# A change to a kernel

A Trainium2 kernel in raw Bass. Each change is traced through the code before it is run; then its result is given, and at the end why.

## The inputs

The reference program's inputs, by name, type and shape:

~~~text
x: float32 [3125, 128]
src: int32 [53125]
dst: int32 [53125]
edge_type_16: int32 [53125]
edge_type_32: int32 [53125]
L0_gnn_self_weight: float32 [128, 128]
L0_gnn_bases: float32 [2, 128, 128]
L0_gnn_base_weights: float32 [16, 2]
L1_gnn_basis: float32 [2, 4, 128, 128]
L1_gnn_comp: float32 [2, 32, 4]
L1_gnn_loop_w: float32 [2, 128, 128]
L1_gnn_bias: float32 [2, 128]
L2_gnn_W: float32 [128, 128]
L2_gnn_b: float32 [128]
L3_gnn_Wq: float32 [128, 128]
L3_gnn_bq: float32 [128]
L3_gnn_Wk: float32 [128, 128]
L3_gnn_bk: float32 [128]
L3_gnn_Wv: float32 [128, 128]
L3_gnn_bv: float32 [128]
~~~

## The kernel

This version passes the check below. Parts that the changes do not touch are left out, as marked.

~~~python
import math
from contextlib import ExitStack
import concourse.bass as bass
from concourse import mybir
F32 = mybir.dt.float32
BF16 = mybir.dt.bfloat16
F16 = mybir.dt.float16
I32 = mybir.dt.int32
ALU = mybir.AluOpType
ACT = mybir.ActivationFunctionType
AX_X = mybir.AxisListType.X
P = 128
N = 3125
E = 53125
D = 128
NT = 25
NP = NT * P
EC = 416
EP = EC * P
R16, R32 = 16, 32
NCO = 10
HEADS, HD = 8, 16
GR = 2
NG = EC // GR
# ... lines 25 to 31 stand in the diff
CSTEP = 8
NSTEP = EC // CSTEP
LEAD = 12
LOADS = 32
HALF = NG // 2
RING = 512
SLAB = RING + W
HI_CUT = (0, 13, NT)
KEYS = NT * W
OHS = 4
PAIRS = (NT + 1) // 2
ZLAG = 12
# ... lines 44 to 49 stand in the diff
NQ = EC // QC
WA = 40
QR = 3
NSW = 164
KRING = 64
KQ = KRING // QC
QRING = 8
OR = 3
AGA = BMAX + WA
# ... lines 59 to 75 left out
DENSE_NO = {}
for n, (slot, t, j) in enumerate(DENSE):
    DENSE_AT.setdefault(slot, []).append((n, t, j))
    DENSE_NO[t, j] = n
# ... lines 80 to 86 left out
C_ONE = C_EPS + 1
# ... lines 88 to 92 left out
C_W = C_ROOM + NG
# ... lines 94 to 125 left out
def program(nc, a, out):
    ctx = ExitStack()
    def sb(name, shape, dt=F32):
        return ctx.enter_context(nc.sbuf_tensor(name, shape, dt))
    def dram(name, shape, dt=F32):
        return nc.dram_tensor(name, shape, dt).ap()
    with ctx:
        d = {
            "h": dram("h_d", [4 * NP, D]),
            "A": dram("A_d", [NT, P, NP], BF16),
            "q": dram("q_d", [NP + WA, QR * D], BF16),
            "kv": dram("kv_d", [NP, 2 * D]),
        }
        con = sb("con", [P, C_W])
        dst_s = sb("dst_s", [P, EC], I32)
# ... lines 141 to 152 stand in the diff
        self.n, self.table, self.places, self.kind, self.nb, self.f0 = n, table, places, kind, nb, f0
        self.weights, self.self_term, self.bias = weights, self_term, bias
        self.x_in, self.x_out, self.end = x_in, x_out, end
def tables(shared):
    pen = shared[:, 0:T_ROW].rearrange("p (k e) -> p k e", k=KB)
    pen_r = shared[0:1, T_ROW:T_FUT].rearrange("p (k b c) -> p k b c", k=KB, b=2)
# ... lines 159 to 165 stand in the diff
        return ctx.enter_context(nc.psum_tensor(name, shape, F32))
    def sem(name):
        return ctx.enter_context(nc.semaphore(name))
    ident = con[:, C_ID:C_ID + P]
    ones_row = con[0:1, C_ONE:C_ONE + P]
    iota = con[:, C_I:C_I + W]
# ... lines 172 to 176 left out
    w_qkv = sb("w_qkv", [P, 3 * D])
    b_rows = sb("b_rows", [1, 6 * D])
    wrel = sb("wrel", [P, 2 * NCO])
    wsplit = sb("wsplit", [P, 3, 2 * NCO], BF16)
# ... lines 181 to 187 stand in the diff
    rel = sb("rel", [P, EC])
    idx2 = sb("idx2", [P, EC], I32)
    lo_f = sb("lo_f", [P, EC])
    key_f = sb("key_f", [P, EC])
    iota_h = sb("iota_h", [P, KEYS], F16)
    itc = sb("itc", [P, 1])
    now = sb("now", [P, 8])
# ... lines 195 to 201 stand in the diff
    xt_s = sb("xt_s", [P, 2, D])
    y = sb("y", [P, 2, D])
    act_o = sb("act_o", [P, 2, D])
    act_r = sb("act_r", [P, 2, D])
    bn6 = sb("bn6", [P, 2, 6])
    mv = sb("mv", [P, 2, 2])
# ... lines 208 to 214 stand in the diff
    span4 = sb("span4", [P, 2, NQ], I32)
    late4 = sb("late4", [P, NQ])
    work = sb("work", [P, NT * SLAB // 2 + OHS * (KEYS + P) // 2])
    coef = shared[:, 0:EC * NCO].rearrange("p (c f) -> p c f", f=NCO)
    pen, pen_r, pen_f, tab = tables(shared)
    w_1 = NT * SLAB // 2
    w_2 = w_1 + OHS * KEYS // 2
    slab = work[:, 0:w_1].bitcast(BF16).rearrange("p (t n) -> p t n", t=NT)
    keys = work[:, w_1:w_2].bitcast(BF16).rearrange("p (c n) -> p c n", c=OHS)
    lows = work[:, w_2:w_2 + OHS * P // 2].bitcast(BF16).rearrange("p (c n) -> p c n", c=OHS)
    A_s = work[:, 0:AB * NP // 2].bitcast(BF16).rearrange("p (b n) -> p b n", b=AB)
    aggT = work[:, AB * NP // 2:AB * NP // 2 + NP]
    typ = H[0:NSTEP].rearrange("p t d -> p (t d)")[:, 0:4 * 512].bitcast(I32).rearrange("p (f e) -> p f e", f=4)
# ... lines 228 to 240 stand in the diff
        "p (k e) -> p k e", k=2)
    pick = agg[0:NSTEP, 3, 0:NSTEP // 4 * P]
    dT = G[:].rearrange("p c d -> p (c d)")[:, 0:KB * (P + 2)].bitcast(I32).rearrange("p (k e) -> p k e", k=KB)
    ends = agg[0:1, 0, 0:2 * (EC + 1)].bitcast(I32).rearrange("p (b c) -> p b c", b=2)
    eq_r = agg[0:1, 1, 0:2 * EC].rearrange("p (b c) -> p b c", b=2)
    eq_f = agg[0:1, 1, 2 * EC:2 * EC + KB]
    bends = agg[:, 2, 0:2 * KB].bitcast(I32).rearrange("p (b k) -> p b k", b=2)
    p_g = psum("p_g", [P, PB, 512])
    p_xt = psum("p_xt", [P, 512])
    p_o = psum("p_o", [P, 512])
    p_d = psum("p_d", [P, 3, 512])
    p_a = p_d[:, 0]
    X_C = P
    s_idx, s_dst, s_typ, s_con, s_ww, s_b = (sem(f"s_{k}") for k in ("idx", "dst", "typ", "con", "ww", "b"))
# ... lines 255 to 260 stand in the diff
    s_it = sem("s_it")
    s_keep, s_xin = sem("s_keep"), sem("s_xin")
    s_S, s_mm, s_added = sem("s_S"), sem("s_mm"), sem("s_added")
# ... lines 264 to 270 stand in the diff
    s_dm, s_da = sem("s_dm"), sem("s_da")
    s_tab = sem("s_tab")
# ... lines 273 to 280 stand in the diff
    Z, M1, GOF, PAS, SHIFT, KEEP = (now[:, k:k + 1] for k in range(6))
    END = NG + 20
    L = [
        Layer(0, a["x"], idx, "res", 2, 0, [w_bases[:, b, :] for b in range(2)], w_self[:], None, XA, XA, END),
        Layer(1, d["h"][0:NP, :], idx, "tanh", 4, 2, [w_basis[:, 0, b, :] for b in range(4)], w_loop[:, 0, :],
              b_rows[:, 0:D], XA, H, END),
        Layer(2, d["h"], idx2, "tanh_res", 4, 6, [w_basis[:, 1, b, :] for b in range(4)], w_loop[:, 1, :],
              b_rows[:, D:2 * D], H, XA, NG + 30),
# ... lines 289 to 301 left out
    def pair_place(p):
        first = 2 * P * p
        width = min(2 * P, NP - first)
# ... lines 305 to 308 left out
        eng.wait_ge(s_go, eng.snap(turn, min_val=1, max_val=1000))
        eng.nop(nofuse=True)
    def passes(eng, count, turn, body):
        with eng.Fori(0, count):
            body()
            pass_end(eng, turn)
    def loops(eng):
        eng.wait_ge(s_np, 7)
        return eng.value_load(np_i[0:1, 0:1], min_val=1, max_val=200)
# ... lines 318 to 321 left out
    with block:
        @block.sync
        def _(sp):
# ... lines 325 to 338 left out
            npass = loops(sp)
# ... lines 340 to 368 left out
            def last_body():
# ... lines 370 to 372 left out
                sp.wait_ge(s_it, 7)
                res_at = sp.value_load(offs_i[0:1, 0:1], min_val=0, max_val=2 * NP)
                out_at = sp.value_load(offs_i[0:1, 1:2], min_val=2 * NP, max_val=3 * NP)
                before = d["h"][bass.ds(res_at, NP), :]
                for t in range(NT):
                    sp.dma_start(XA[:, t, :], before[t * P:(t + 1) * P, :]).then_inc(s_xin, 16)
                region = d["h"][bass.ds(out_at, NP), :]
                for t in range(NT):
                    store_rows(l, t, region)
                    if t + AB < NT:
                        load_counts(t + AB)
                sp.wait_ge(s_st, 16 * NT)
            def post_body():
                for t in range(NT):
                    rows = slice(t * P, (t + 1) * P)
# ... lines 388 to 403 stand in the diff
            pass_end(sp, turn)
        @block.gpsimd
# ... lines 406 to 412 stand in the diff
                    pool.wait_ge(s_it, 4)
                for c in range(EC):
                    g = c // GR
                    if g >= GP and c % (4 * GR) == 0:
                        pool.wait_ge(s_mm, g - GP + 4)
                    pool.indirect_dma_start(G[:, c % GRING, :], None, l.table,
                                            bass.IndirectOffsetOnAxis(ap=l.places[:, c:c + 1], axis=0)
                                            ).then_inc(s_arr[g % GP], 16)
            def post_body():
# ... lines 422 to 424 left out
                for c in range(CB):
                    first = 0 if c < CB - 1 else 2
                    runs = a["flat"][first:EP + first].rearrange("(k x) -> k x", x=CB * P)
                    pool.dma_start(dT[c * HEADS:(c + 1) * HEADS],
                                   runs[:, c * P - first:(c + 1) * P + 2 - first].partition_broadcast(HEADS)
# ... lines 430 to 437 stand in the diff
        @block.tensor
        def _(pe):
            turn = pe.alloc_register("turn_pe")
            pe.reg_mov(turn, 0)
            pe.wait_ge(s_con, 16)
            pe.wait_ge(s_ww, 16 * 7)
            npass = loops(pe)
# ... lines 445 to 450 left out
            def coef_sum(s, turned):
# ... lines 452 to 456 left out
                for j in range(4):
                    for k in range(3):
                        last = pe.matmul(p_xt[:, X_C + j * 2 * NCO:X_C + (j + 1) * 2 * NCO],
                                         oht[:, s % 2, j * P:(j + 1) * P], wsplit[:, k, :], start=(k == 0), stop=(k == 2))
                last.then_inc(s_cmm, 1)
            def sums(l, g, landed):
                width = l.nb * W
# ... lines 464 to 467 left out
                for k in range(GR):
                    c = g * GR + k
                    last = pe.matmul(p_g[:, g % PB, 0:width], G[:, c % GRING, :], S[:, c % (SRING * GR), 0:width],
                                     start=(k == 0), stop=(k == GR - 1))
                last.then_inc(s_mm, 1)
            def counts(b, half):
# ... lines 474 to 477 left out
                for k in range(GR):
                    slot = (b * GR + k) % OHS
                    last = pe.matmul(p_d[:, 1 + half, 0:(hi - lo) * W], lows[:, slot, :], keys[:, slot, lo * W:hi * W],
# ... lines 481 to 490 left out
            def product(l, t):
                pe.wait_ge(s_added, READY[t])
                pe.wait_ge(s_xtc, t + 1)
                if t > 0:
                    pe.wait_ge({"res": s_y, "tanh": s_done, "tanh_res": s_tanh}[l.kind], t)
                rows = slice(t * P, (t + 1) * P)
                for b in range(l.nb):
                    pe.matmul(p_o[:, 0:D], agg[:, b, rows], l.weights[b], start=(b == 0), stop=False)
                last = pe.matmul(p_o[:, 0:D], xt_s[:, t % 2, :], l.self_term, start=False, stop=(l.bias is None))
                if l.bias is not None:
                    last = pe.matmul(p_o[:, 0:D], ones_row, l.bias, start=False, stop=True)
                last.then_inc(s_o, 1)
            def dense(n, t, j):
                cols = slice(j * DB, min((j + 1) * DB, NP))
                width = cols.stop - cols.start
                if j == 0:
                    pe.wait_ge(s_q[4], t + 1)
                    pe.wait_ge(s_A[t % AB], 16 * (t // AB + 1))
# ... lines 509 to 515 stand in the diff
                here = pe.snap(turn, min_val=0, max_val=1000)
                landed = [here * (16 * GR * len(range(k, NG, GP))) for k in (0, GP - 1)]
                if l.n == 2:
                    pe.wait_ge(s_it, 19)
                coefs = turned = 0
                for i in range(-LEAD, l.end):
# ... lines 522 to 529 left out
                    if l.n < 2 and 0 <= i - 2 < NG:
# ... lines 531 to 535 left out
                        product(l, t)
                    if l.n == 2:
                        for n, t, j in DENSE_AT.get(i, []):
                            dense(n, t, j)
# ... lines 540 to 547 stand in the diff
                    pe.wait_ge(s_xtc, t - 1)
                pe.transpose((p_xt, p_o)[t % 2][:, 0:D], XA[:, t, :], ident).then_inc(s_xtr, 1)
            def qkv(t):
# ... lines 551 to 558 stand in the diff
                    if i < NT:
                        last_product(i)
                    if 0 <= i - 2 < NT:
                        last_transposed(i - 2)
                    if 0 <= i - 3 < NT:
                        qkv(i - 3)
            passes(pe, npass, turn, lambda: sums_body(L[0]))
            passes(pe, npass, turn, lambda: sums_body(L[1]))
            passes(pe, iterations(pe), turn, lambda: sums_body(L[2]))
# ... lines 568 to 570 left out
        def _(act):
            act.dma_start(con[:], a["con"]).then_inc(s_con, 16)
# ... lines 573 to 578 left out
            npass = loops(act)
            def coef_out(s):
                act.wait_ge(s_cmm, s + 1)
                act.activation(coef[:, s * CSTEP:(s + 1) * CSTEP, :].rearrange("p c f -> p (c f)"),
                               p_xt[:, X_C:X_C + CSTEP * NCO], ACT.Copy).then_inc(s_cf, 1)
            def copy_transposed(t, used):
# ... lines 585 to 587 left out
                act.activation(xt_s[:, t % 2, :], p_xt[:, 0:D], ACT.Copy).then_inc(s_xtc, 1)
            def tanh(l, t):
                act.wait_ge(s_o, t + 1)
                if l.kind == "tanh":
                    act.activation(l.x_out[:, t, :], p_o[:, 0:D], ACT.Tanh).then_inc(s_done, 1)
                else:
# ... lines 594 to 596 left out
                    act.activation(act_r[:, t % 2, :], p_o[:, 0:D], ACT.Relu, scale=Z).then_inc(s_tanh, 1)
            def deviation(t):
# ... lines 599 to 601 left out
                act.activation(std[:, t % 2, :], mv[:, t % 2, 1:2], ACT.Sqrt, bias=con[:, C_EPS:C_EPS + 1],
                               scale=1.0).then_inc(s_std, 1)
            def last_copy(t):
                act.wait_ge(s_xtr, t + 1)
                if t >= 2:
                    act.wait_ge(s_qkv, t - 1)
                act.activation(xt_s[:, t % 2, :], (p_xt, p_o)[t % 2][:, 0:D], ACT.Copy).then_inc(s_xtc, 1)
            def qkv_out(t):
# ... lines 610 to 617 stand in the diff
                    act.activation(agg[:].rearrange("p b n -> p (b n)"), agg[:].rearrange("p b n -> p (b n)"), ACT.Copy,
                                   scale=KEEP).then_inc(s_keep, 1)
                for i in range(-LEAD, l.end):
                    if l.n == 0 and (s := step_at(i + 7)) is not None:
                        coef_out(s)
                    if (t := tile_at(i + 1)) is not None:
                        copy_transposed(t, s_o)
                    if l.kind != "res" and (t := tile_at(i - 4)) is not None:
                        tanh(l, t)
# ... lines 627 to 637 stand in the diff
            passes(act, npass, turn, lambda: sums_body(L[1]))
            passes(act, iterations(act), turn, lambda: sums_body(L[2]))
            post_body()
# ... lines 641 to 646 stand in the diff
            dve.tensor_tensor(span_r[:, 0], last_b, base_b[:], ALU.subtract).then_inc(s_prep, 1)
            dve.wait_ge(s_prep, 2)
            dve.tensor_scalar(span_r[:, 1], span_r[:, 0], 683.0, None, ALU.mult).then_inc(s_np, 1)
            dve.wait_ge(s_con, 16)
            dve.tensor_tensor(late_r, base_b[:], con[:, C_LIM:C_LIM + NG], ALU.is_lt).then_inc(s_np, 1)
            dve.wait_ge(s_np, 2)
            dve.tensor_scalar(span_r[:, 0], span_r[:, 1], 14, None, ALU.logical_shift_right).then_inc(s_np, 1)
            dve.tensor_reduce(npf[:, N_LATE:N_LATE + 1], late_r, AX_X, ALU.max).then_inc(s_np, 1)
            dve.wait_ge(s_np, 4)
            dve.tensor_reduce(npf[:, N_SPAN:N_SPAN + 1], span_r[:, 0], AX_X, ALU.max).then_inc(s_np, 1)
            dve.wait_ge(s_np, 5)
            dve.scalar_tensor_tensor(npass_f, npf[:, N_LATE:N_LATE + 1], 1.0, npf[:, N_SPAN:N_SPAN + 1], ALU.add,
                                     ALU.add).then_inc(s_np, 1)
            dve.wait_ge(s_np, 6)
            dve.tensor_copy(np_i[:, 0:1], npf[0:1, N_NP:N_NP + 1]).then_inc(s_np, 1)
            dve.wait_ge(s_np, 7)
            npass = dve.value_load(np_i[0:1, 0:1], min_val=1, max_val=200)
# ... lines 664 to 670 left out
            dve.tensor_tensor(wrest[:, 0], wrel[:], wsplit[:, 0, :], ALU.subtract).then_inc(s_b, 1)
# ... lines 672 to 674 left out
            dve.tensor_tensor(wrest[:, 1], wrest[:, 0], wsplit[:, 1, :], ALU.subtract).then_inc(s_b, 1)
# ... lines 676 to 678 left out
            dve.tensor_tensor(full_r, base_b[:], con[:, C_ROOM:C_ROOM + NG], ALU.is_gt).then_inc(s_fl, 1)
            dve.tensor_tensor(runs_r, firsts[:, 0:EC], lasts[:, 1:EC + 1], ALU.is_equal).then_inc(s_fl, 1)
            dve.tensor_scalar(neg_f, npass_f, -1.0, None, ALU.mult)
            dve.memset(itc[:], 0.0)
            dve.wait_ge(s_fl, 2)
            dve.tensor_reduce(npf[:, N_FULL:N_FULL + 1], full_r, AX_X, ALU.max).then_inc(s_fl, 1)
            dve.tensor_reduce(npf[:, N_RUNS:N_RUNS + 1], runs_r, AX_X, ALU.max).then_inc(s_fl, 1)
            dve.wait_ge(s_fl, 4)
            dve.tensor_tensor(npf[:, N_NF:N_NF + 1], npf[:, N_FULL:N_FULL + 1], npf[:, N_RUNS:N_RUNS + 1],
                              ALU.max).then_inc(s_fl, 1)
            dve.wait_ge(s_fl, 5)
            dve.scalar_tensor_tensor(f_no, npass_f, 1.0, npf[:, N_NF:N_NF + 1], ALU.is_gt, ALU.max).then_inc(s_fl, 1)
            dve.wait_ge(s_fl, 6)
# ... lines 692 to 707 stand in the diff
            dve.tensor_tensor(span4[:, 0], last4[:], base4[:], ALU.subtract).then_inc(s_n4, 1)
            dve.tensor_tensor(late4[:], base4[:], con[:, C_LIM4:C_LIM4 + NQ], ALU.is_lt).then_inc(s_n4, 1)
            dve.wait_ge(s_n4, 2)
            dve.tensor_scalar(span4[:, 1], span4[:, 0], 410.0, None, ALU.mult).then_inc(s_n4, 1)
            dve.tensor_reduce(n_f[:, 0:1], late4[:], AX_X, ALU.max).then_inc(s_n4, 1)
            dve.wait_ge(s_n4, 4)
            dve.tensor_scalar(span4[:, 0], span4[:, 1], 14, None, ALU.logical_shift_right).then_inc(s_n4, 1)
            dve.wait_ge(s_n4, 5)
            dve.tensor_reduce(n_f[:, 1:2], span4[:, 0], AX_X, ALU.max).then_inc(s_n4, 1)
            dve.wait_ge(s_n4, 6)
            dve.scalar_tensor_tensor(n_w, n_f[:, 0:1], 1.0, n_f[:, 1:2], ALU.add, ALU.add).then_inc(s_n4, 1)
            dve.wait_ge(s_n4, 7)
            dve.tensor_scalar(n_f[:, 3:4], n_w, 1.0, None, ALU.is_gt).then_inc(s_n4, 1)
            dve.wait_ge(s_n4, 8)
            dve.scalar_tensor_tensor(n_f[:, 3:4], n_f[:, 3:4], 1.0, n_w, ALU.add, ALU.mult).then_inc(s_n4, 1)
            dve.wait_ge(s_n4, 9)
            dve.tensor_copy(ns_i[:], n_f[0:1, 3:4]).then_inc(s_n4, 1)
            dve.tensor_scalar(later, sweeps, n_w, None, ALU.is_ge).then_inc(s_tb, 1)
            dve.tensor_scalar(width, sweeps, float(WA), None, ALU.mult).then_inc(s_tb, 1)
            dve.wait_ge(s_tb, 2)
            dve.tensor_scalar(back, later, n_w, -float(WA), ALU.mult, ALU.mult).then_inc(s_tb, 1)
# ... lines 729 to 743 left out
            def factors(l, g):
# ... lines 745 to 750 left out
                for k in range(GR):
                    c = c0 + k
                    last = dve.scalar_tensor_tensor(S[:, slot + k, 0:l.nb * W].rearrange("p (b w) -> p b w", w=W),
# ... lines 754 to 804 left out
            def residual(l, t):
                if t == 0:
                    dve.wait_ge(s_xin, 16 if l.n == 0 else 16 * NT)
                if l.kind == "tanh_res":
# ... lines 809 to 812 left out
                    dve.tensor_tensor(y[:, t % 2, :], y[:, t % 2, :], act_r[:, t % 2, :], ALU.add).then_inc(s_y, 1)
                else:
                    dve.wait_ge(s_o, t + 1)
                    dve.tensor_tensor(y[:, t % 2, :], p_o[:, 0:D], XA[:, t, :], ALU.add).then_inc(s_y, 1)
# ... lines 817 to 819 left out
            def moments(t):
                dve.wait_ge(s_bs, t + 1)
                if t >= 2:
                    dve.wait_ge(s_done, t - 1)
                dve.bn_aggr(mv[:, t % 2, :], bn6[:, t % 2, :]).then_inc(s_ba, 1)
            def inverse(t):
                dve.wait_ge(s_std, t + 1)
                dve.reciprocal(rstd[:, t % 2, :], std[:, t % 2, :]).then_inc(s_rs, 1)
            def normalise(t):
                dve.wait_ge(s_rs, t + 1)
# ... lines 830 to 836 stand in the diff
                    return
                dve.wait_ge(s_q[step - 1], t + 1)
                if step == 1:
                    ins = dve.tensor_tensor(r[:, 0], values, row[:, 0, :], ALU.subtract)
                elif step == 2:
                    ins = dve.tensor_copy(row[:, 1, :], r[:, 0])
                elif step == 3:
                    ins = dve.tensor_tensor(r[:, 1], r[:, 0], row[:, 1, :], ALU.subtract)
                else:
                    ins = dve.tensor_copy(row[:, 2, :], r[:, 1])
                ins.then_inc(s_q[step], 1)
            def dense_add(n, t, j):
                cols = slice(j * DB, min((j + 1) * DB, NP))
                width = cols.stop - cols.start
                dve.wait_ge(s_dm, n + 1)
                if t == 0:
                    dve.tensor_copy(aggT[:, cols], p_d[:, n % 3, 0:width]).then_inc(s_da, 1)
                    return
                dve.wait_ge(s_da, DENSE_NO[t - 1, j] + 1)
                dve.tensor_tensor(aggT[:, cols], aggT[:, cols], p_d[:, n % 3, 0:width], ALU.add).then_inc(s_da, 1)
            def iteration_start():
                dve.tensor_scalar(Z, itc[:], npass_f, None, ALU.is_ge).then_inc(s_it, 1)
                dve.tensor_scalar(M1, itc[:], npass_f, None, ALU.is_lt).then_inc(s_it, 1)
                dve.wait_ge(s_it, 2)
# ... lines 861 to 884 left out
            def sums_body(l):
                for i in range(-LEAD, l.end):
# ... lines 887 to 907 left out
                        if (t := tile_at(i - 9)) is not None:
                            normalise(t)
                    if l.n == 2:
                        for n, t, j in DENSE_AT.get(i - 1, []):
# ... lines 912 to 924 stand in the diff
                dve.tensor_tensor(eq_r, ends[:, :, 0:EC], ends[:, :, 1:EC + 1], ALU.is_equal).then_inc(s_tab, 1)
                dve.tensor_tensor(eq_f, ends[:, 1, 0:EC:CB], ends[:, 1, CB:EC + 1:CB], ALU.is_equal).then_inc(s_tab, 1)
                dve.tensor_tensor(cont[:], bends[:, 0], bends[:, 1], ALU.is_equal).then_inc(s_tab, 1)
                dve.wait_ge(s_tab, 4)
                dve.tensor_scalar(pen_r[:, :, 0, 1:CB + 1], eq_r[:, 0].rearrange("p (k c) -> p k c", c=CB), -1.0, -LOW,
                                  ALU.add, ALU.mult).then_inc(s_tab, 1)
                dve.tensor_scalar(pen_r[:, :, 1, 0:CB], eq_r[:, 1].rearrange("p (k c) -> p k c", c=CB), -1.0, -LOW,
                                  ALU.add, ALU.mult).then_inc(s_tab, 1)
                dve.tensor_scalar(pen_f[:, :, 0:KB], bc(eq_f, 1, HEADS), -1.0, -LOW, ALU.add, ALU.mult).then_inc(s_tab, 1)
            def chunk_tables():
# ... lines 935 to 937 left out
                dve.tensor_scalar(pen, pen, -1.0, -LOW, ALU.add, ALU.mult).then_inc(s_tab, 1)
                dve.wait_ge(s_tab, 9)
            def last_front(t):
                dve.wait_ge(s_o, t + 1)
                if t >= 2:
                    dve.wait_ge(s_done, t - 1)
# ... lines 944 to 979 stand in the diff
                        chunk_tables()
            def pass_close():
                dve.reg_add(turn, turn, 1)
                dve.wait_ge(s_end, dve.snap(turn, min_val=1, max_val=1000) * 4)
                dve.nop(nofuse=True)
                dve.sem_clear(per_pass)
                dve.sem_inc(s_go, 1)
# ... lines 987 to 994 stand in the diff
                    dve.wait_ge(s_bad, 2 * HALF)
                    pass_close()
            with dve.Fori(0, iterations(dve)):
                iteration_start()
                sums_body(L[2])
# ... lines 1000 to 1003 left out
def attention(nc, ctx, out, d, con, dst_s, base4, ns_i, x3, idx, shared, cont):
    def sb(name, shape, dt=F32):
        return ctx.enter_context(nc.sbuf_tensor(name, shape, dt))
    def psum(name, shape):
        return ctx.enter_context(nc.psum_tensor(name, shape, F32))
    def sem(name):
        return ctx.enter_context(nc.semaphore(name))
# ... lines 1011 to 1014 left out
    G = sb("G2", [P, KRING, 2 * D])
    agg = sb("agg2", [P, 2, AGA])
# ... lines 1017 to 1031 left out
    RB = sb("RB", [1, HEADS, KB + 1])
# ... lines 1033 to 1046 left out
    mv = sb("mv2", [P, 2, 2])
    std = sb("std2", [P, 2, 1])
    rstd = sb("rstd2", [P, 2, 1])
# ... lines 1050 to 1057 left out
    s_lay, s_keep = sem("s_lay2"), sem("s_keep")
# ... lines 1059 to 1064 left out
    s_z1, s_z2, s_ot, s_po, s_y, s_bs, s_ba, s_std, s_rs, s_done = (
# ... lines 1066 to 1081 left out
    def passes(eng, ns, turn, body):
        with eng.Fori(0, ns):
            body()
            eng.reg_add(turn, turn, 1)
            eng.sem_inc(s_end, 1)
            eng.wait_ge(s_go, eng.snap(turn, min_val=1, max_val=1000))
            eng.nop(nofuse=True)
# ... lines 1089 to 1091 left out
    with block:
        @block.sync
        def _(sp):
# ... lines 1095 to 1105 left out
            def store(t):
                rows = min(N - t * P, P)
                sp.wait_ge(s_done, t + 1)
                sp.dma_start(out[t * P:t * P + rows, :], o_s[0:rows, t % OR, :]).then_inc(s_os[t % OR], 16)
            def body():
                sp.wait_ge(s_lay, 2)
                for k in range(-2, KB + 3):
                    if batch(k + 2):
                        for j in range(4):
                            window((k + 2) * 4 + j)
                    for t in in_step(k - 1):
                        store(t)
                for k in range(OR):
                    sp.wait_ge(s_os[k], 16 * len(range(k, NT, OR)))
            passes(sp, ns, turn, body)
        @block.gpsimd
        def _(pool):
# ... lines 1123 to 1125 left out
            def body():
                for c in range(EC):
                    if c >= KRING and c % (2 * QC) == 0:
                        pool.wait_ge(s_pv, (c - KRING) // QC + 2)
                    pool.indirect_dma_start(G[:, c % KRING, :], None, d["kv"],
                                            bass.IndirectOffsetOnAxis(ap=idx[:, c:c + 1], axis=0)
                                            ).then_inc(s_ar[c // QC % KQ], 16)
            passes(pool, ns, turn, body)
        @block.tensor
        def _(pe):
# ... lines 1136 to 1142 left out
            def one_hot_rows(q):
# ... lines 1144 to 1148 left out
                for c in range(QC):
                    last = pe.matmul(p_oh[0:QR * WA, c * P:(c + 1) * P], ohn[:, k % 2, j * QC + c, :], idb[:],
                                     start=True, stop=True)
                last.then_inc(s_oh, 1)
            def queries(q):
# ... lines 1154 to 1157 left out
                for c in range(QC):
                    last = pe.matmul(p_qe[:, q % 2, c * D:(c + 1) * D], oht[:, q % QRING, c * P:(c + 1) * P],
                                     QW[:, q % QRING, :], start=True, stop=True)
                last.then_inc(s_qe, 1)
            def rows(k):
# ... lines 1163 to 1183 left out
            def window_sums(q):
# ... lines 1185 to 1193 left out
                for c in range(QC):
                    last = pe.matmul(p_w[0:HEADS, q % 2, WA:2 * WA], ps[:, k % 2, j * QC + c, :],
# ... lines 1196 to 1213 left out
            def body():
                for k in STEPS:
                    now, mid, old, nxt = batch(k), batch(k - 1), batch(k - 2), batch(k + 1)
                    if old:
                        window_sums(4 * k - 8)
                        window_sums(4 * k - 7)
                    if mid:
                        scores_t(k - 1)
                    if now:
                        queries(4 * k)
                        queries(4 * k + 1)
                    if mid:
                        rows(k - 1)
                    if old:
                        window_sums(4 * k - 6)
                    if mid:
                        columns(k - 1)
                    if now:
                        queries(4 * k + 2)
                    if nxt:
                        one_hot_rows(4 * k + 4)
                    if old:
                        window_sums(4 * k - 5)
                    if nxt:
                        one_hot_rows(4 * k + 5)
                    if mid:
                        weights_back(k - 1)
                        if k > 1:
                            difference(k - 1)
                    if now:
                        queries(4 * k + 3)
                    if nxt:
                        one_hot_rows(4 * k + 6)
                        one_hot_rows(4 * k + 7)
                    for t in in_step(k):
                        output_t(t)
            passes(pe, ns, turn, body)
        @block.scalar
        def _(act):
# ... lines 1253 to 1290 left out
            def deviation(t):
# ... lines 1292 to 1294 left out
                act.activation(std[:, t % 2, :], mv[:, t % 2, 1:2], ACT.Sqrt, bias=con[:, C_EPS:C_EPS + 1],
                               scale=1.0).then_inc(s_std, 1)
            def body():
                act.wait_ge(s_lay, 1)
                act.activation(agg[:], agg[:], ACT.Copy, scale=cur[:, 2:3]).then_inc(s_keep, 1)
                for k in STEPS:
                    mid, nxt = batch(k - 1), batch(k + 1)
                    if mid:
                        penalties(k - 1)
                        rows_copy(k - 1)
                        rows_ordered(k - 1)
                        columns_copy(k - 1)
                    for t in in_step(k - 1):
                        deviation(t)
                    if nxt:
                        one_hot_copy(4 * k + 4)
                    if mid:
                        weights(k - 1)
                    if nxt:
                        one_hot_copy(4 * k + 5)
                    if mid:
                        weights_copy(k - 1)
                        if k > 1:
                            fade(k - 1)
                    if nxt:
                        one_hot_copy(4 * k + 6)
                        one_hot_copy(4 * k + 7)
            passes(act, ns, turn, body)
        @block.vector
        def _(dve):
# ... lines 1325 to 1380 left out
            def row_max(k):
# ... lines 1382 to 1390 left out
                last = dve.tensor_copy(RB[0:1, :, k], R1[0:1, 1, :, 0])
                if k + 1 < KB:
                    dve.tensor_copy(R0[0:1, 0, :, 0], R1[0:1, 0, :, CB])
                    last = dve.tensor_copy(R0[0:1, 1, :, CB], fut[0:1, 1, :, k + 2])
# ... lines 1395 to 1466 left out
            with dve.Fori(0, ns):
# ... lines 1468 to 1470 left out
                for k in STEPS:
                    now, mid, old, nxt = batch(k), batch(k - 1), batch(k - 2), batch(k + 1)
# ... lines 1473 to 1570 left out
~~~

## The check

Each version is built for the chip and then run in the instruction-level simulator with its race detector on. The run must end, and the outputs must be finite and agree with the reference within bounds. A version can fail by a data race, a semaphore race, a deadlock, NaN or inf, wrong values, a read of memory that it has not written, or a refusal by the build. The simulator fills memory that was never written with NaN and refuses most reads of bytes that still belong to an earlier tile.

## Change 1, to the kernel above

~~~diff
--- before.py
+++ after.py
@@ -25,7 +25,7 @@
 W = 24
 BMAX = NP + 8
 AGW = BMAX + W
-GRING = 48
+GRING = 44
 GP = GRING // GR
 SRING = 4
 PB = 3
@@ -44,6 +44,7 @@
 DB = 512
 DBLK = math.ceil(NP / DB)
 AB = 3
+QS = 5
 KB = 26
 CB = EC // KB
 QC = 4
@@ -141,12 +142,13 @@
         base4 = sb("base4", [P, NQ], I32)
         n_f = sb("n_f", [P, 4])
         ns_i = sb("ns_i", [1, 1], I32)
-        XA = sb("XA", [P, NT, D])
+        XH = sb("XH", [P, 2 * NT, D])
+        XA = XH[:, 0:NT]
         idx = sb("idx", [P, EC], I32)
         shared = sb("shared", [P, T_W])
         cont = sb("cont", [P, KB])
         with ExitStack() as mid:
-            sum_layers(nc, mid, a, d, con, dst_s, base4, n_f, ns_i, XA, idx, shared, cont)
+            sum_layers(nc, mid, a, d, con, dst_s, base4, n_f, ns_i, XH, idx, shared, cont)
         attention(nc, ctx, out, d, con, dst_s, base4, ns_i, XA, idx, shared, cont)
 class Layer:
     def __init__(self, n, table, places, kind, nb, f0, weights, self_term, bias, x_in, x_out, end):
@@ -159,7 +161,7 @@
     pen_f = shared[0:1, T_FUT:T_TAB].rearrange("p (h k) -> p h k", h=HEADS)
     tab = shared[:, T_TAB:T_W].rearrange("p (s f) -> p s f", f=4)
     return pen, pen_r, pen_f, tab
-def sum_layers(nc, ctx, a, d, con, dst_s, base4, n_f, ns_i, XA, idx, shared, cont):
+def sum_layers(nc, ctx, a, d, con, dst_s, base4, n_f, ns_i, XH, idx, shared, cont):
     def sb(name, shape, dt=F32):
         return ctx.enter_context(nc.sbuf_tensor(name, shape, dt))
     def psum(name, shape):
@@ -181,7 +183,7 @@
     wrest = sb("wrest", [P, 2, 2 * NCO])
     base_b = sb("base_b", [P, NG], I32)
     npf = sb("npf", [P, 10])
-    np_i = sb("np_i", [1, 2], I32)
+    np_i = sb("np_i", [1, 3], I32)
     base_w = sb("base_w", [1, NG], I32)
     ring_w = sb("ring_w", [1, NG], I32)
     rel_0 = sb("rel_0", [P, EC])
@@ -195,7 +197,11 @@
     offs_i = sb("offs_i", [1, 2], I32)
     wz = sb("wz", [P, D])
     bz = sb("bz", [1, D])
-    H = sb("H", [P, NT, D])
+    XA, H = XH[:, 0:NT], XH[:, NT:2 * NT]
+    q_f = sb("q_f", [P, 3, D])
+    b_parts = sb("b_parts", [1, 3, 4 * D], BF16)
+    b_three = sb("b_three", [3, 4 * D], BF16)
+    one_three = sb("one_three", [3, P], BF16)
     agg = sb("agg", [P, 4, AGW])
     G = sb("G", [P, GRING, D])
     S = sb("S", [P, SRING * GR, 4 * W])
@@ -208,7 +214,7 @@
     std = sb("std", [P, 2, 1])
     rstd = sb("rstd", [P, 2, 1])
     kv_s = sb("kv_s", [P, 3, 2 * D])
-    q_s = sb("q_s", [P, 3, QR, D], BF16)
+    q_s = sb("q_s", [P, QS, QR, D], BF16)
     q_r = sb("q_r", [P, 2, 2, D])
     q_z = sb("q_z", [WA, QR * D], BF16)
     last4 = sb("last4", [P, NQ], I32)
@@ -228,13 +234,14 @@
     early = H[:].rearrange("p t d -> p (t d)")[:, 4 * 512:]
     firsts, lasts = (early[:, k * (EC + 1):(k + 1) * (EC + 1)].bitcast(I32) for k in range(2))
     last_b = early[:, 2 * (EC + 1):2 * (EC + 1) + NG].bitcast(I32)
-    span_r = agg[:, 0, 0:2 * NG].bitcast(I32).rearrange("p (b g) -> p b g", b=2)
-    late_r = agg[:, 0, 2 * NG:3 * NG]
-    full_r = agg[:, 0, 3 * NG:4 * NG]
-    runs_r = agg[:, 0, 4 * NG:4 * NG + EC]
-    t_0 = 4 * NG + EC
-    later, back, width = (agg[:, 0, t_0 + k * NSW:t_0 + (k + 1) * NSW] for k in range(3))
-    part_i = agg[:, 1, 0:2 * EC].bitcast(I32).rearrange("p (b c) -> p b c", b=2)
+    kv_flat = kv_s[:].rearrange("p t d -> p (t d)")
+    span_r = kv_flat[:, 0:2 * NG].bitcast(I32).rearrange("p (b g) -> p b g", b=2)
+    late_r = kv_flat[:, 2 * NG:3 * NG]
+    full_r = act_r[:].rearrange("p t d -> p (t d)")[:, 0:NG]
+    runs_r = q_r[:].rearrange("p t k d -> p (t k d)")[:, 0:EC]
+    later, back, width = (q_s[:, k].rearrange("p s d -> p (s d)").bitcast(F32)[:, 0:NSW] for k in range(3))
+    high_i, low_i = key_f[:].bitcast(I32), lo_f[:].bitcast(I32)
+    b_rest = q_r[0:1].rearrange("p t k d -> p (t k d)")
     typ_b = agg[0:NSTEP, 2, 0:1024].bitcast(BF16).rearrange("p (f e) -> p f e", f=4)
     pick_b = agg[0:NSTEP, 2, 1024:1024 + NSTEP // 4 * P // 2].bitcast(BF16)
     oht = agg[:, 2, 1024 + NSTEP // 4 * P // 2:1536 + NSTEP // 4 * P // 2].bitcast(BF16).rearrange(
@@ -255,6 +262,7 @@
     s_runs, s_iota, s_fl, s_part, s_tb = (sem(f"s_{k}") for k in ("runs", "iota", "fl", "part", "tb"))
     s_prep, s_np, s_lay = sem("s_prep"), sem("s_np"), sem("s_lay")
     s_b4, s_n4, s_qz, s_qzd = sem("s_b4"), sem("s_n4"), sem("s_qz"), sem("s_qzd")
+    s_b3, s_b3d = sem("s_b3"), sem("s_b3d")
     s_end, s_go = sem("s_end"), sem("s_go")
     s_dT, s_rows = sem("s_dT"), sem("s_rows")
     s_arr = [sem(f"s_arr{k}") for k in range(GP)]
@@ -264,7 +272,6 @@
     s_pick, s_eq, s_cmm, s_cf = sem("s_pick"), sem("s_eq"), sem("s_cmm"), sem("s_cf")
     s_xtr, s_xtc, s_o, s_tanh = sem("s_xtr"), sem("s_xtc"), sem("s_o"), sem("s_tanh")
     s_y0, s_y, s_bs, s_ba, s_std, s_rs, s_done = (sem(f"s_{k}") for k in ("y0", "y", "bs", "ba", "std", "rs", "done"))
-    s_xz, s_nrm = sem("s_xz"), sem("s_nrm")
     s_hot, s_bmm, s_bad, s_fold, s_spill, s_zero = (sem(f"s_{k}") for k in ("hot", "bmm", "bad", "fold", "spill", "zero"))
     s_ast = [sem(f"s_ast{k}") for k in range(2)]
     s_A = [sem(f"s_A{k}") for k in range(AB)]
@@ -273,8 +280,8 @@
     s_qkv, s_kv, s_st = sem("s_qkv"), sem("s_kv"), sem("s_st")
     s_q = [sem(f"s_q{k}") for k in range(5)]
     s_kvst = [sem(f"s_kvst{k}") for k in range(3)]
-    s_qst = [sem(f"s_qst{k}") for k in range(3)]
-    per_pass = range(s_it.num, s_qst[2].num + 1)
+    s_qst = [sem(f"s_qst{k}") for k in range(QS)]
+    per_pass = range(s_it.num, s_qst[QS - 1].num + 1)
     N_NP, N_LATE, N_SPAN, N_FULL, N_RUNS, N_BAD, N_F, N_NF, N_IT, N_NEG = range(10)
     npass_f, neg_f = npf[:, N_NP:N_NP + 1], npf[:, N_NEG:N_NEG + 1]
     f_ok, f_no = npf[:, N_F:N_F + 1], npf[:, N_BAD:N_BAD + 1]
@@ -388,16 +395,20 @@
                     sp.wait_ge(s_kv, t + 1)
                     sp.dma_start(d["kv"][rows, :], kv_s[:, t % 3, :]).then_inc(s_kvst[t % 3], 16)
                     sp.wait_ge(s_q[4], t + 1)
-                    sp.dma_start(d["q"][rows, :], q_s[:, t % 3].rearrange("p s d -> p (s d)")).then_inc(s_qst[t % 3], 16)
+                    sp.dma_start(d["q"][rows, :], q_s[:, t % QS].rearrange("p s d -> p (s d)")).then_inc(s_qst[t % QS], 16)
                 for k in range(3):
                     sp.wait_ge(s_kvst[k], 16 * len(range(k, NT, 3)))
-                    sp.wait_ge(s_qst[k], 16 * len(range(k, NT, 3)))
+                for k in range(QS):
+                    sp.wait_ge(s_qst[k], 16 * len(range(k, NT, QS)))
             passes(sp, npass, turn, lambda: sums_body(L[0]))
             sp.wait_ge(s_qz, 1)
             sp.dma_start(d["q"][NP:, :], q_z[:]).then_inc(s_qzd, 16)
             for k in (2, 3):
                 sp.dma_start(d["h"][k * NP:(k + 1) * NP, :], a["x"]).then_inc(s_qzd, 16)
             sp.wait_ge(s_qzd, 48)
+            sp.wait_ge(s_b3, 5)
+            for k in range(3):
+                sp.dma_start(b_three[k:k + 1, :], b_parts[:, k]).then_inc(s_b3d, 16)
             passes(sp, npass, turn, lambda: sums_body(L[1]))
             passes(sp, iterations(sp), turn, last_body)
             post_body()
@@ -406,7 +417,8 @@
         def _(pool):
             turn = pool.alloc_register("turn_pool")
             pool.reg_mov(turn, 0)
-            npass = loops(pool)
+            count = pool.alloc_register("npass_pool")
+            pool.reg_mov(count, 1)
             pool.wait_ge(s_idx, 16)
             def body(l):
                 if l.n == 2:
@@ -430,8 +442,12 @@
                                    ).then_inc(s_dT, 16)
                 pool.wait_ge(s_rows, 48)
                 pool.wait_ge(s_dT, 16 * CB)
-            passes(pool, npass, turn, lambda: body(L[0]))
-            passes(pool, npass, turn, lambda: body(L[1]))
+            def first_body():
+                body(L[0])
+                pool.wait_ge(s_np, 7)
+                pool.load([count], np_i[0:1, 0:1])
+            passes(pool, pool.snap(count, min_val=1, max_val=200), turn, first_body)
+            passes(pool, loops(pool), turn, lambda: body(L[1]))
             passes(pool, iterations(pool), turn, lambda: body(L[2]))
             post_body()
             pass_end(pool, turn)
@@ -509,7 +525,7 @@
                 if n >= 3:
                     pe.wait_ge(s_da, n - 2)
                 for k in range(QR):
-                    last = pe.matmul(p_d[:, n % 3, 0:width], q_s[:, t % 3, k, :], A_s[:, t % AB, cols], start=(k == 0),
+                    last = pe.matmul(p_d[:, n % 3, 0:width], q_s[:, t % QS, k, :], A_s[:, t % AB, cols], start=(k == 0),
                                      stop=(k == QR - 1))
                 last.then_inc(s_dm, 1)
             def sums_body(l):
@@ -540,8 +556,10 @@
             def last_product(t):
                 if t >= 3:
                     pe.wait_ge(s_y, t - 2)
+                if t == 0:
+                    pe.wait_ge(s_b3d, 48)
                 pe.matmul(p_g[:, t % 3, 0:D], aggT[:, t * P:(t + 1) * P], w_lin[:], start=True, stop=False)
-                pe.matmul(p_g[:, t % 3, 0:D], ones_row, b_rows[:, 2 * D:3 * D], start=False, stop=True).then_inc(s_o, 1)
+                pe.matmul(p_g[:, t % 3, 0:D], one_three[:], b_three[:, 0:D], start=False, stop=True).then_inc(s_o, 1)
             def last_transposed(t):
                 pe.wait_ge(s_done, t + 1)
                 if t >= 2:
@@ -551,8 +569,10 @@
                 pe.wait_ge(s_xtc, t + 1)
                 if t >= 3:
                     pe.wait_ge(s_kv, t - 2)
+                if t == 0:
+                    pe.wait_ge(s_b3d, 48)
                 pe.matmul(p_d[:, t % 3, 0:3 * D], xt_s[:, t % 2, :], w_qkv[:], start=True, stop=False)
-                pe.matmul(p_d[:, t % 3, 0:3 * D], ones_row, b_rows[:, 3 * D:6 * D], start=False,
+                pe.matmul(p_d[:, t % 3, 0:3 * D], one_three[:], b_three[:, D:4 * D], start=False,
                           stop=True).then_inc(s_qkv, 1)
             def post_body():
                 for i in range(NT + 4):
@@ -610,8 +630,16 @@
                 act.wait_ge(s_qkv, t + 1)
                 if t >= 3:
                     act.wait_ge(s_kvst[t % 3], 16 * (t // 3))
-                act.activation(H[:, t, :], p_d[:, t % 3, 0:D], ACT.Copy, scale=float(HD) ** -0.5)
+                    act.wait_ge(s_q[1], t - 2)
+                if t >= QS:
+                    act.wait_ge(s_qst[t % QS], 16 * (t // QS))
+                act.activation(q_f[:, t % 3, :], p_d[:, t % 3, 0:D], ACT.Copy, scale=float(HD) ** -0.5)
+                act.activation(q_s[:, t % QS, 0, :], p_d[:, t % 3, 0:D], ACT.Copy,
+                               scale=float(HD) ** -0.5).then_inc(s_q[0], 1)
                 act.activation(kv_s[:, t % 3, :], p_d[:, t % 3, D:3 * D], ACT.Copy).then_inc(s_kv, 1)
+            def part(t, k):
+                act.wait_ge(s_q[2 * k - 1], t + 1)
+                act.activation(q_s[:, t % QS, k, :], q_r[:, t % 2, k - 1, :], ACT.Copy).then_inc(s_q[2 * k], 1)
             def sums_body(l):
                 if l.n == 2:
                     act.wait_ge(s_it, 9)
@@ -627,11 +655,15 @@
                     if l.kind != "tanh" and (t := tile_at(i - 8)) is not None:
                         deviation(t)
             def post_body():
-                for i in range(NT + 4):
+                for i in range(NT + 8):
                     if i < NT:
                         deviation(i)
                     if 0 <= i - 2 < NT:
                         last_copy(i - 2)
+                    if 0 <= i - 7 < NT:
+                        part(i - 7, 2)
+                    if 0 <= i - 5 < NT:
+                        part(i - 5, 1)
                     if 0 <= i - 3 < NT:
                         qkv_out(i - 3)
             passes(act, npass, turn, lambda: sums_body(L[0]))
@@ -641,6 +673,9 @@
             pass_end(act, turn)
         @block.vector
         def _(dve):
+            dve.memset(work[:, 0:w_1], 0.0).then_inc(s_part, 1)
+            dve.memset(agg[:, 0:2, :], 0.0).then_inc(s_part, 1)
+            dve.memset(one_three[:], 1.0).then_inc(s_part, 1)
             dve.wait_ge(s_dst, 48)
             dve.tensor_tensor(rel_0[:].rearrange("p (g k) -> p g k", k=GR), dst_s[:].rearrange("p (g k) -> p g k", k=GR),
                               bc(base_b[:], 2, GR), ALU.subtract).then_inc(s_prep, 1)
@@ -692,16 +727,16 @@
             dve.tensor_scalar(f_ok, f_no, -1.0, 1.0, ALU.mult, ALU.add).then_inc(s_fl, 1)
             dve.scalar_tensor_tensor(npf[:, N_IT:N_IT + 1], f_no, 1.0, npass_f, ALU.add, ALU.mult).then_inc(s_fl, 1)
             dve.wait_ge(s_fl, 8)
-            dve.tensor_copy(np_i[:, 1:2], npf[0:1, N_IT:N_IT + 1]).then_inc(s_fl, 1)
+            dve.tensor_copy(np_i[:, 1:2], npf[0:1, N_IT:N_IT + 1])
+            dve.tensor_scalar(np_i[:, 2:3], npf[0:1, N_BAD:N_BAD + 1], float(NT), None, ALU.mult).then_inc(s_fl, 1)
             dve.wait_ge(s_idx, 16)
-            dve.memset(work[:, 0:w_1], 0.0).then_inc(s_part, 1)
-            dve.tensor_scalar(part_i[:, 0], idx[:], 7, None, ALU.logical_shift_right).then_inc(s_part, 1)
-            dve.tensor_scalar(part_i[:, 1], idx[:], P - 1, None, ALU.bitwise_and).then_inc(s_part, 1)
+            dve.tensor_scalar(high_i, idx[:], 7, None, ALU.logical_shift_right).then_inc(s_part, 1)
+            dve.tensor_scalar(low_i, idx[:], P - 1, None, ALU.bitwise_and).then_inc(s_part, 1)
             dve.tensor_scalar(ring_w[:], base_b[0:1, :], RING - 1, None, ALU.bitwise_and).then_inc(s_part, 1)
-            dve.wait_ge(s_part, 4)
-            dve.scalar_tensor_tensor(key_f[:], part_i[:, 0], float(W), rel_0[:], ALU.mult, ALU.add).then_inc(s_part, 1)
-            dve.tensor_copy(lo_f[:], part_i[:, 1]).then_inc(s_part, 1)
             dve.wait_ge(s_part, 6)
+            dve.scalar_tensor_tensor(key_f[:], high_i, float(W), rel_0[:], ALU.mult, ALU.add).then_inc(s_part, 1)
+            dve.tensor_copy(lo_f[:], low_i).then_inc(s_part, 1)
+            dve.wait_ge(s_part, 8)
             n_w, sweeps = n_f[:, 2:3], con[:, C_I:C_I + NSW]
             dve.memset(q_z[:], 0.0).then_inc(s_qz, 1)
             dve.wait_ge(s_b4, 32)
@@ -830,7 +865,7 @@
                 dve.tensor_scalar(XA[:, t, :], y[:, t % 2, :], mv[:, t % 2, 0:1], rstd[:, t % 2, :], ALU.subtract,
                                   ALU.mult).then_inc(s_done, 1)
             def split(t, step, values, n, after):
-                r, row = q_r[:, t % 2], q_s[:, t % 3]
+                r, row = q_r[:, t % 2], q_s[:, t % QS]
                 if step == 0:
                     dve.wait_ge(after, n)
                     dve.tensor_copy(row[:, 0, :], values).then_inc(s_q[0], 1)
@@ -912,13 +947,23 @@
                             dense_add(n, t, j)
                         for step in range(5):
                             if (t := tile_at(i - 10 - step)) is not None:
-                                if step == 0 and t >= 3:
-                                    dve.wait_ge(s_dm, DENSE_NO[t - 3, DBLK - 1] + 1)
+                                if step == 0 and t >= QS:
+                                    dve.wait_ge(s_dm, DENSE_NO[t - QS, DBLK - 1] + 1)
                                 split(t, step, XA[:, t, :], t + 1, s_done)
                     if l.n < 2 and i == NG + 2:
                         dve.tensor_scalar(rel[:], rel[:], -float(W), None, ALU.add).then_inc(s_it, 1)
                         dve.tensor_scalar(base_w[:], base_w[:], float(W), float(BMAX), ALU.add,
                                           ALU.min).then_inc(s_it, 1)
+            def bias_parts():
+                dve.tensor_copy(b_parts[:, 0], b_rows[:, 2 * D:6 * D]).then_inc(s_b3, 1)
+                dve.wait_ge(s_b3, 1)
+                dve.tensor_tensor(b_rest, b_rows[:, 2 * D:6 * D], b_parts[:, 0], ALU.subtract).then_inc(s_b3, 1)
+                dve.wait_ge(s_b3, 2)
+                dve.tensor_copy(b_parts[:, 1], b_rest).then_inc(s_b3, 1)
+                dve.wait_ge(s_b3, 3)
+                dve.tensor_tensor(b_rest, b_rest, b_parts[:, 1], ALU.subtract).then_inc(s_b3, 1)
+                dve.wait_ge(s_b3, 4)
+                dve.tensor_copy(b_parts[:, 2], b_rest).then_inc(s_b3, 1)
             def row_tables():
                 dve.memset(shared[0:1, T_ROW:T_TAB], LOW).then_inc(s_tab, 1)
                 dve.wait_ge(s_rows, 48)
@@ -944,36 +989,31 @@
                 dve.scalar_tensor_tensor(y[:, t % 2, :], p_g[:, t % 3, 0:D], 0.0, XA[:, t, :], ALU.max,
                                          ALU.add).then_inc(s_y, 1)
                 statistics(t)
-                dve.tensor_scalar(XA[:, t, :], XA[:, t, :], f_no, None, ALU.mult).then_inc(s_xz, 1)
                 moments(t)
-            def last_back(t):
+            def last_back(t, aside):
                 inverse(t)
                 dve.wait_ge(s_rs, t + 1)
-                dve.tensor_scalar(act_o[:, t % 2, :], y[:, t % 2, :], mv[:, t % 2, 0:1], rstd[:, t % 2, :], ALU.subtract,
-                                  ALU.mult).then_inc(s_nrm, 1)
-                dve.wait_ge(s_nrm, t + 1)
-                dve.wait_ge(s_xz, t + 1)
-                dve.scalar_tensor_tensor(XA[:, t, :], act_o[:, t % 2, :], f_ok, XA[:, t, :], ALU.mult,
-                                         ALU.add).then_inc(s_done, 1)
+                dve.tensor_scalar(XH[:, t:t + NT + 1, :][:, bass.ds(aside, 1), :].rearrange("p a d -> p (a d)"),
+                                  y[:, t % 2, :], mv[:, t % 2, 0:1], rstd[:, t % 2, :], ALU.subtract,
+                                  ALU.mult).then_inc(s_done, 1)
+            def rest(t, k):
+                dve.wait_ge(s_q[2 * k - 2], t + 1)
+                if k == 2 and t >= 2:
+                    dve.wait_ge(s_q[4], t - 1)
+                before = q_f[:, t % 3, :] if k == 1 else q_r[:, t % 2, 0]
+                dve.tensor_tensor(q_r[:, t % 2, k - 1], before, q_s[:, t % QS, k - 1, :],
+                                  ALU.subtract).then_inc(s_q[2 * k - 1], 1)
             def post_body():
-                for i in range(NT + 7):
+                aside = dve.value_load(np_i[0:1, 2:3], min_val=0, max_val=NT)
+                for i in range(NT + 6):
                     if i < NT:
                         last_front(i)
                     if 0 <= i - 6 < NT:
-                        split(i - 6, 4, None, None, None)
-                    if 0 <= i - 5 < NT:
-                        split(i - 5, 2, None, None, None)
+                        rest(i - 6, 2)
+                    if 0 <= i - 1 < NT:
+                        last_back(i - 1, aside)
                     if 0 <= i - 4 < NT:
-                        t = i - 4
-                        if t >= 3:
-                            dve.wait_ge(s_qst[t % 3], 16 * (t // 3))
-                        split(t, 0, H[:, t, :], t + 1, s_kv)
-                    if 0 <= i - 1 < NT:
-                        last_back(i - 1)
-                    if 0 <= i - 5 < NT:
-                        split(i - 5, 3, None, None, None)
-                    if 0 <= i - 4 < NT:
-                        split(i - 4, 1, H[:, i - 4, :], None, None)
+                        rest(i - 4, 1)
                     if i == 8:
                         row_tables()
                     if i == 14:
@@ -987,8 +1027,10 @@
             for l in L[0:2]:
                 dve.tensor_copy(rel[:], rel_0[:]).then_inc(s_lay, 1)
                 dve.tensor_copy(base_w[:], base_b[0:1, :]).then_inc(s_lay, 1)
-                dve.memset(agg[:, 0:l.nb, :], 0.0).then_inc(s_lay, 1)
-                dve.wait_ge(s_lay, 3 * (l.n + 1))
+                if l.n == 1:
+                    dve.memset(agg[:], 0.0).then_inc(s_lay, 1)
+                    bias_parts()
+                dve.wait_ge(s_lay, 2 + 3 * l.n)
                 with dve.Fori(0, npass):
                     sums_body(l)
                     dve.wait_ge(s_it, 2)
~~~

### Trace

**Step 1. Hunks in order.**
- GRING goes 48 to 44, so GP = GRING // GR goes 24 to 22. This touches the G slots and the list s_arr.
- QS = 5 sizes q_s and s_qst, and extends per_pass.
- XA and H become halves of one tensor, XH.
- np_i gains a third word; q_f, b_parts, b_three and one_three are new.
- Preamble scratch (span_r, late_r, full_r, runs_r, later/back/width, part_i) moves from agg into kv_s, act_r, q_r, q_s, key_f and lo_f.
- s_b3 and s_b3d are new; s_xz and s_nrm go.
- SP stores q by QS and copies three bias rows.
- Pool starts layer 0 with a register count and loads npass at the end of the body.
- PE adds biases through a bf16 K=3 matmul.
- ACT writes q_f and q_s and gains part().
- DVE memsets move to the start; s_part counts, the s_lay target, last_back and rest change.

**Step 2. The G ring.** The gather is `G[:, c % GRING, :]` with `.then_inc(s_arr[g % GP], 16)`. Its gate is `if g >= GP and c % (4 * GR) == 0: pool.wait_ge(s_mm, g - GP + 4)`. With GR = 2 the gate falls on c a multiple of 8, so g a multiple of 4.

Old numbers: GP = 24. The first reuse is c = 48, g = 24; both conditions hold, and the wait is s_mm >= 4, which covers groups 24..27 overwriting 0..3.

New numbers: GP = 22.
- c = 40: g = 20, below 22, so no wait.
- c = 44: g = 22, but 44 % 8 = 4, so no wait. The slot is 44 % 44 = 0.
- c = 45, 46, 47 use slots 1, 2, 3, also with no wait.
- c = 48: g = 24, wait s_mm >= 6. This covers groups 24..27 over 2..5.
- Middle, c = 96: g = 48, wait s_mm >= 30; groups 48..51 overwrite 26..29. Enough.
- Last gate, c = 408: g = 204, wait 186; groups 204..207 overwrite 182..185. Enough.

Only groups 22 and 23 escape. Is another wait in their way? In layer 0 Pool has `pool.wait_ge(s_idx, 16)` and then the printed loop, with nothing else inside it. No line makes c = 44 wait for `pe.matmul(... G[:, c % GRING, :] ...)` of group 0, whose completion is s_mm = 1.

**Step 3. Could the DMAs be ordered anyway?** The gathers of c = 0 and c = 44 both write G slot 0. The Trainium skill's DMA page states that DMAs on one queue or engine are not ordered in their writes, and that a completion semaphore is the ordering available. Pool waits on no s_arr between them, so this is a write after write with nothing ordering it. PE's read of slot 0 for group 0 is also unordered with the write of c = 44: PE needs S from DVE, after DVE's long preamble, while Pool no longer waits even for npass. Pool may reach c = 44 first, and group 0 would then multiply rows of group 22.

The same escape touches s_arr[0]: c = 0, 1 and c = 44, 45 all add to it, so the first threshold of 32 can be met by a mixture. That is a semaphore fault beside the data fault, with the same cause. It recurs in each layer.

**Step 4. s_part and the memsets.** Three early increments plus high_i, low_i and ring_w make 6; `dve.wait_ge(s_part, 6)`. key_f and lo_f make 8; wait 8. key_f is overwritten in place from its own int32 view, element on element; so is lo_f. Agg's planes 0 and 1 are cleared before any layer 0 add, and the wait for 8 covers them. s_lay: layer 0 gives 2, layer 1 gives 5, and `2 + 3 * l.n` agrees.

**Step 5. Scratch extents.** span_r and late_r take 3 * 208 = 624 of kv_s's 768 words. full_r takes 208 of 256; runs_r 416 of 512. A q_s slot is 384 bf16, or 192 words, against NSW = 164. b_rest takes all 512 of q_r. All fit.

**Step 6. Biases.** DVE's chain reaches s_b3 = 5; SP waits 5 and makes three row copies, s_b3d = 48; PE waits 48 before both uses. one_three is ordered through DVE's s_part wait, then s_b3 and s_b3d. Each operand starts at partition 0, K = 3 and both are bf16. Widths 128 and 384 stay within one bank.

**Step 7. The q pipeline in post_body.** Does rest(t, 1) overwrite q_r[t % 2, 0] while ACT's part(t-2, 1) reads it? At DVE step i = t + 4, `rest(i - 6, 2)` runs first and waits s_q[2] >= t - 1, which is that read's completion. For k = 2 the explicit s_q[4] wait does it. q_f slot t % 3 is held by `act.wait_ge(s_q[1], t - 2)`, and q_s slot t % 5 by s_qst. For deadlock: DVE step i needs ACT step i - 1 at most, and ACT step i needs DVE's front(i) or step i - 1. No cycle shows.

**Step 8. last_back.** For t = 24 the slice is XH[:, 24:50], 26 rows; aside is 0 or 25, so it stays inside. np_i's third word is written before the s_fl increment, and DVE's later passes lie between. f_no = 1 sends the result to H and leaves XA as it was, as the blend did.

**Step 9. Pool's count.** It starts at 1 and is reloaded inside the body. Whether the Fori bound follows the rewritten register is the builder's matter, and for npass = 1 it makes no difference.

**Step 10. Forecast.** The ranking is led by step 2: the first ring wrap, c = 44..47, is ungated because 22 is not a multiple of 4. It exists in the first pass, before any changed code in layer 1 or the post phase. The expected report is an unordered access to G; the s_arr ambiguity is the second candidate, since both start from the same gathers. The other places traced close.

Verdict before the run: it fails with a data race (chance of passing: 4 in 100).

### Result

The version failed with a data race.

~~~text
RaceCondition: Single-core race (core 0)
WRITE(G) without proper synchronization with prior op WRITE(G) that updates s_arr0 to 16, but this WRITE only waited on s_arr0 >= 0. Both are SDMA packets (numbered per (queue, engine) ring, over the whole run, in the order their producers registered them): prior is packets on SWDGE queue 0 (qPoolDynamic) engines 0,1,2,3,4,5,6,7,8,9,10,11,12,13,14,15 (#0 on engine 0); current is packets on SWDGE queue 0 (qPoolDynamic) engines 0,1,2,3,4,5,6,7,8,9,10,11,12,13,14,15 (#44 on engine 0): same ring (engine 0), but no packet from #0 up to (not including) #44 carries DMB or WB, and a bit on the later p [cut]
Prior Instruction I-746 :  PL DMACopy out=[dt.float32@G_set:[[5632, 128], [1, 128]]] in=[dt.float32@in_x_set:[[128, 3200], [1, 128]], dt.int32@idx_set:[[416, 128], [1, 1]], R[Pool_last_index_744]] queue=qPoolDynamic mode=Copy oob_is_err=True cce_op=AluOpType.bypass single_packet=False ant_dge_precooked=False  update:S[s_arr0]+=16
Current Instruction I-878 :  PL DMACopy out=[dt.float32@G_set:[[5632, 128], [1, 128]]] in=[dt.float32@in_x_set:[[128, 3200], [1, 128]], dt.int32@idx_set+44:[[416, 128], [1, 1]], R[Pool_last_index_876]] queue=qPoolDynamic mode=Copy oob_is_err=True cce_op=AluOpType.bypass single_packet=False ant_dge_precooked=False  update:S[s_arr0]+=16
~~~

## Trying a fix

Step 2 found this fault. In the message, #0 and #44 are the gathers for c = 0 and c = 44, both writing G slot 0 and raising s_arr0. "s_arr0 >= 0" shows that Pool waited for no arrival, because the gate skips c = 44.

~~~diff
--- before.py
+++ after.py
@@ -426,5 +426,5 @@
                 for c in range(EC):
                     g = c // GR
-                    if g >= GP and c % (4 * GR) == 0:
+                    if g >= GP and (c - GRING) % (4 * GR) == 0:
                         pool.wait_ge(s_mm, g - GP + 4)
                     pool.indirect_dma_start(G[:, c % GRING, :], None, l.table,
~~~

The gates now fall at c = 44, 52, up to 412, where g is 22, 26, up to 206. Each wait of g - 18 frees the eight slots of groups g - 22 to g - 19, and group 0's matmul follows both of its arrivals. The last wait is 188 of 208, so no deadlock appears. The risk is a second fault in the moved scratch, the post phase or the left-out arrival thresholds. Chance of passing: 80 in 100.

The patched version failed with a data race.

~~~text
RaceCondition: Single-core race (core 0)
WRITE(q_r) without proper synchronization with prior op READ(q_r) which is DVE instruction #4034, but this WRITE is only synchronized with DVE instructions through #4031.
Prior Instruction I-28773 : DVE TensorTensor wait:S[s_q4]>=19 out=[dt.float32@q_r_set+128:[[512, 128], [1, 128]]] in=[dt.float32@q_r_set:[[512, 128], [1, 128]], dt.bfloat16@q_s_set+128:[[1920, 128], [1, 128]]] op=AluOpType.subtract  update:S[s_q3]++1
Current Instruction I-28775 : DVE TensorTensor wait:S[s_q0]>=23 out=[dt.float32@q_r_set:[[512, 128], [1, 128]]] in=[dt.float32@q_f_set+128:[[384, 128], [1, 128]], dt.bfloat16@q_s_set+768:[[1920, 128], [1, 128]]] op=AluOpType.subtract  update:S[s_q1]++1
~~~

### A second try, on top of the first

The first fault is gone: the run reaches `post_body`, where a second fault that the first one hid now shows. DVE's #4034 is `rest(20, 2)`: its wait is s_q4 >= 19, and it reads `q_r[:, 0, 0]`. The current write is `rest(22, 1)`: s_q0 >= 23, into the same half. Both stand at i = 26. Step 7 cleared this pair through s_q[2], but that covers ACT's read only; DVE's own read raises s_q3 and nothing waits for it. Up to i = 25, `last_back` stands between the two, and its wait for s_rs follows that read. At i = 26 it has ended, since i - 1 < NT fails. The change's `rest` lacks the wait. It belongs there: s_q[3] >= t - 1, the count after `rest(t - 2, 2)`, which covers t = 22, 23 and 24.

~~~diff
--- before.py
+++ after.py
@@ -999,4 +999,6 @@
             def rest(t, k):
                 dve.wait_ge(s_q[2 * k - 2], t + 1)
+                if k == 1 and t >= 2:
+                    dve.wait_ge(s_q[3], t - 1)
                 if k == 2 and t >= 2:
                     dve.wait_ge(s_q[4], t - 1)
~~~

For t = 22 the wait is s_q3 >= 21, which `rest(20, 2)` supplies earlier in the same DVE step, and for t = 2 it is s_q3 >= 1 from `rest(0, 2)`. It therefore cannot deadlock, and later increments of s_q3 are ordered after it. The k = 2 write is already held by s_q[4], and the q_s and q_f slots by s_qst and s_q[1]. What remains is a fault later in the post phase or in attention, or wrong values. Chance of passing: 85 in 100.

The patched version passed the check.

The run confirms both repairs together, in the simulator and not on a chip. The patch removes both reported faults and keeps GRING = 44, while up to t = 21 the wait repeats what s_rs orders. The second cause says of s_q3 "nothing waits for it"; ACT's `part` with k = 2 does, but `rest(22, 1)` does not follow that wait. The first forecast's "follows both of its arrivals" rests on left-out lines. The gate hunk was run alone first and moved the failure from `G` to `q_r`; the `rest` hunk was not run alone, and no hunk of the change itself was.

## Why change 1 failed

The rule comes from the code: a gate at c a multiple of 8 meets the first wrap only if GP is a multiple of 4. Before the change GP = 24, and c = 48 waited for `s_mm` >= 4.

A chip would be exposed too: by the DMA page, two DMAs on one queue are not ordered in their writes, and only the completion semaphore orders them.

The second rule: the check does not take DVE's program order as ordering a read before a later write. Whether a chip would let that write overtake the read is not shown here, so for this fault the wait is known only to satisfy the check.

The trace in hindsight. The forecast rested on the right cause of the first failure. Steps 2 and 3 decided it, and they hold. The other fault it named, mixed counts on `s_arr[0]`, has the same origin and goes with it in the patched version, where group 22 waits for `s_mm` >= 4. Step 7 checked ACT's read of `q_r[t % 2, 0]` but not DVE's own read by `rest(t - 2, 2)` before `rest(t, 1)` overwrites it; the second run stopped there, so the closing words of step 10 were too wide. Step 9 left the bound of Pool's loop to the builder. The patched version keeps `pool.snap(count, min_val=1, max_val=200)`, and its pass does not settle what happens for npass above 1, since the value of npass in the run is not shown.

To carry over. When a ring's size changes, recompute the first index that wraps and check that a wait issued only at every n-th index falls on it, or before it with a count that covers it: here, count the gate from GRING or keep GP a multiple of 4. In a software pipeline, check the last steps too, where a stage that supplied an ordering wait has already ended.
